# A change to a kernel

A Trainium2 kernel in raw Bass. Each change is traced through the code before it is run; then its result is given, and at the end why.

## The inputs

From the reference program:

~~~python
kernel_name = 'mk_pixart_resid_d4_seqx_r8_f18e18'
~~~

The reference program's inputs, by name, type and shape:

~~~text
x: float32 [4, 512, 128]
ctx_1024: float32 [4, 77, 128]
condB_pt: float32 [4]
condB_tau: float32 [4]
fside_BxS2_0: float32 [4, 77]
_lenS2: int32 [4]
L0_xcond_W_a: float32 [128, 128]
L0_xcond_W_c: float32 [128, 256]
L0_ffn_gw: float32 [128, 32]
L0_ffn_gb: float32 [32]
L0_ffn_w1: float32 [32, 128, 64]
L0_ffn_b1: float32 [32, 64]
L0_ffn_w3: float32 [32, 128, 64]
L0_ffn_b3: float32 [32, 64]
L0_ffn_w2: float32 [32, 64, 128]
L0_ffn_b2: float32 [32, 128]
L0_ffn_sw1: float32 [128, 128]
L0_ffn_sb1: float32 [128]
L0_ffn_sw3: float32 [128, 128]
L0_ffn_sb3: float32 [128]
L0_ffn_sw2: float32 [128, 128]
L0_ffn_sb2: float32 [128]
L1_xcond_Wq: float32 [128, 128]
L1_xcond_bq: float32 [128]
L1_xcond_Wk: float32 [128, 128]
L1_xcond_bk: float32 [128]
L1_xcond_Wv: float32 [128, 128]
L1_xcond_bv: float32 [128]
L1_xcond_Wo: float32 [128, 128]
L1_xcond_bo: float32 [128]
L1_ffn_router_w: float32 [8, 128]
L1_ffn_w1: float32 [8, 128, 512]
L1_ffn_w2: float32 [8, 512, 128]
L2_xcond_Wq: float32 [128, 128]
L2_xcond_bq: float32 [128]
L2_xcond_Wk: float32 [128, 128]
L2_xcond_bk: float32 [128]
L2_xcond_Wv: float32 [128, 128]
L2_xcond_bv: float32 [128]
L2_xcond_Wo: float32 [128, 128]
L2_xcond_bo: float32 [128]
L2_ffn_controller: float32 [128, 16, 4]
L2_ffn_f1: float32 [128, 16, 4, 64]
L2_ffn_f2: float32 [16, 4, 64, 128]
L2_ffn_bias: float32 [16, 4, 64]
L3_xcond_W_a: float32 [128, 128]
L3_xcond_W_c: float32 [128, 256]
L3_ffn_Wr: float32 [128, 8]
L3_ffn_br: float32 [8]
L3_ffn_ln_g: float32 [128]
L3_ffn_ln_b: float32 [128]
L3_ffn_W1: float32 [8, 128, 512]
L3_ffn_b1: float32 [8, 512]
L3_ffn_W2: float32 [8, 512, 128]
L3_ffn_b2: float32 [8, 128]
~~~

## The kernel

This version passes the check below. Parts that the changes do not touch are left out, as marked.

~~~python
import numpy as np
from contextlib import ExitStack
import concourse.bass as bass
from concourse import mybir
BATCH, SEQ, D, KEYS = 4, 512, 128, 77
P = 128
TPC = SEQ // P
NT = BATCH * TPC
E0, F0 = 32, 64
PAIRS = E0 // 2
E1, F1 = 8, 512
FC = F1 // P
# ... lines 13 to 20 left out
REGION = NT * P
# ... lines 22 to 40 left out
WINDOW_ATT, GATED, HEADS_ATT, TOPK, CHOICE = range(5)
LAYERS = [(WINDOW_ATT, 0), (GATED, 0), (HEADS_ATT, 1), (TOPK, 1), (HEADS_ATT, 2), (CHOICE, 2),
          (WINDOW_ATT, 3), (TOPK, 3)]
# ... lines 44 to 46 left out
def build(nc, x_in, small_in, lens_in, w13_in, w2_in, l1w1_in, l1w2_in, f1_in, f2_in, l3w1_in,
# ... lines 48 to 50 left out
    layers = LAYERS[:n_layers]
    ctx = ExitStack()
    with ctx:
# ... lines 54 to 141 left out
        carry = sb("carry", [P, 2 * E1])
# ... lines 143 to 158 left out
        block_row = sb("block_row", [P, 40], i32)
# ... lines 160 to 181 left out
        xs = nc.dram_tensor("rows_in", (E1 * REGION, D), f32).ap()
# ... lines 183 to 210 left out
        def _(pe):
            def mm(out_, lhsT, rhs, start=True, stop=True, **kw):
                return nc.tensor.matmul(out_, lhsT, rhs, start=start, stop=stop, **kw)
            def prep_xt(n):
                bank = claim(pe, 7, ("xt", n))
                pe.wait_ge(sem("xn_ready"), n + 1)
                s, c = divmod(n, BATCH)
                for t in range(TPC):
                    src = XN[:, n % 2, t, :]
                    last = nc.tensor.transpose(bank[:, tile_(t)], src, ident[:])
                last.then_inc(bank_full[7], 1)
# ... lines 222 to 250 left out
            def window_layer(s, l):
                def front(c):
                    n = 4 * s + c
                    prep_xt(n)
                    b = c % 2
                    bank = claim(pe, b, ("sc", s, c))
                    if c == 0:
                        drained(pe, ("Mk", l))
                    drained(pe, ("xt", n))
                    for t in range(TPC):
                        last = mm(bank[:, t * KEYS:(t + 1) * KEYS], XNT[:, tile_(4 * c + t)],
                                  Mk[l][:, c * KEYS:(c + 1) * KEYS])
                    last.then_inc(bank_full[b], 1)
                def back(c):
                    b = 2 + c % 2
                    bank = claim(pe, b, ("eT", s, c))
                    pe.wait_ge(sem(f"probs_ready{s}"), c + 1)
                    for t in range(TPC):
                        last = nc.tensor.transpose(bank[0:KEYS, tile_(t)], sc[:, c % 2, t, :], ident[:])
                    last.then_inc(bank_full[b], 1)
                    b = 4 + c % 2
                    bank = claim(pe, b, ("pre", s, c))
                    if c == 0:
                        drained(pe, ("Vw", l))
                    drained(pe, ("eT", s, c))
                    for t in range(TPC):
                        mm(bank[:, tile_(t)], eT[:, c % 2, tile_(t)], Vw[l][:, c, :], stop=False)
# ... lines 278 to 288 stand in the diff
                    drained(pe, ("xt", 4 * s + c))
                    for t in range(TPC):
                        mm(bank[:, t * E0:(t + 1) * E0], XNT[:, tile_(4 * c + t)], small("gw"), stop=False)
                        last = mm(bank[:, t * E0:(t + 1) * E0], ones_row[:], small("gb"), start=False)
                    last.then_inc(bank_full[7], 1)
                def gatesT(c):
                    bank = claim(pe, 7, ("cwT", s, c))
                    pe.wait_ge(sem("cw_ready"), c + 1)
                    for t in range(TPC):
                        last = nc.tensor.transpose(bank[0:E0, tile_(t)], cw[:, c % 2, t, :], ident[:])
                    last.then_inc(bank_full[7], 1)
                def up(c, i):
                    xc = XNT[:, chunk(c)]
                    w1 = SLOT[0][:, i * P:(i + 1) * P] if i < PAIRS else small("sw1")
                    w3 = SLOT[0][:, 2048 + i * P:2048 + (i + 1) * P] if i < PAIRS else small("sw3")
                    b = i % 2
                    mm(claim(pe, b, ("A", c, i))[:], w1, xc).then_inc(bank_full[b], 1)
                    mm(claim(pe, 2 + b, ("C", c, i))[:], w3, xc).then_inc(bank_full[2 + b], 1)
                    if i < PAIRS:
                        mm(claim(pe, 4 + b, ("G", c, i))[:], pairsel[:, i, :], cw3[:, c % 2, :])\
# ... lines 309 to 319 left out
                def back(c):
                    bank = claim(pe, 7, ("ob", c))
                    drained(pe, ("oT", c))
                    for t in range(TPC):
                        last = nc.tensor.transpose(bank[:, tile_(t)], outT[:, tile_(t)], ident[:])
                    last.then_inc(bank_full[7], 1)
                prep_xt(4 * s)
                logits(0)
                gatesT(0)
                pe.wait_ge(sem("w13_loaded"), 16)
                for c in range(BATCH):
                    drained(pe, ("cwT", s, c))
                    pe.wait_ge(sem("cw3_ready"), c + 1)
                    for i in range(PAIRS + 1):
                        up(c, i)
                        if i == 2 and c:
                            back(c - 1)
                        if c + 1 < BATCH:
                            if i == 5:
                                prep_xt(4 * s + c + 1)
                            if i == 6:
                                logits(c + 1)
# ... lines 342 to 346 left out
                back(BATCH - 1)
            def routing(s, l):
                w = CHOICES[l] * E1
                def logits(c):
                    n = 4 * s + c
                    prep_xt(n)
                    bank = claim(pe, 6, ("rl", s, c))
                    drained(pe, ("xt", n))
                    for t in range(TPC):
                        last = mm(bank[:, t * E1:(t + 1) * E1], XNT[:, tile_(4 * c + t)],
                                  small("rwT" if l == 1 else "wr"), stop=l == 1)
                        if l == 3:
                            last = mm(bank[:, t * E1:(t + 1) * E1], ones_row[:], small("br"), start=False)
                    last.then_inc(bank_full[6], 1)
                def count(c):
                    bank = claim(pe, 5, ("cum", s, c))
                    pe.wait_ge(sem(f"onehot_ready{s}"), c + 1)
                    out_ = bank[:, 0:TPC * w].rearrange("p (t n) -> p t n", t=TPC)
                    mm(out_, tri[:], ohb[:, :, 0:w], stop=False, skip_group_check=True)
                    for t in range(TPC):
                        one = ohb[:, t, 0:w]
                        if t + 1 < TPC:
                            mm(out_[:, t + 1:TPC, :], ones_b[:], one.unsqueeze(1).to_broadcast([P, TPC - 1 - t, w]),
                               start=False, stop=False, skip_group_check=True)
                        last = mm(bank[:, TPC * w:(TPC + 1) * w], ones_b[:], one, start=False,
                                  stop=t == TPC - 1, skip_group_check=True)
                    last.then_inc(bank_full[5], 1)
                return logits, count
            def heads_layer(s, l):
# ... lines 376 to 427 left out
                ahead = layers[s + 1:s + 2] == [(TOPK, 1)]
                logits, count = routing(s + 1, 1)
                prep_xt(4 * s)
                query(0)
                for u in range(FINISH_AT[-1] + 1 if ahead else NT + 4):
# ... lines 433 to 438 left out
                    if u < NT and u % TPC == 2 and u // TPC + 1 < BATCH:
                        prep_xt(4 * s + u // TPC + 1)
# ... lines 441 to 447 left out
                    if ahead and u in LOGITS_AT:
                        logits(LOGITS_AT.index(u))
                    if ahead and u in CHOOSE_AT:
                        count(CHOOSE_AT.index(u))
            def topk_layer(s, l):
# ... lines 453 to 462 left out
                    mm(bank[:], XBT[:, b // 4 % 4, tile_(b % 4)], SLOT[2][:, bass.ds(columns[b], F1)])\
                        .then_inc(bank_full[b % 2], 1)
                def hiddenT(b):
                    bank = claim(pe, 2 + b % 2, ("HT", s, b))
                    drained(pe, ("U", s, b))
                    for f in range(FC):
                        last = nc.tensor.transpose(bank[:, tile_(f)], HS[:, b % 2, tile_(f)], ident[:])
                    last.then_inc(bank_full[2 + b % 2], 1)
                def down(b):
                    k = 4 + b // 4 % 2
                    bank = claim(pe, k, ("Yd", s, b // 4)) if b % 4 == 0 else PS[k]
                    if l == 3:
                        mm(bank[:, tile_(b % 4)], ones_row[:], b2row[:, bass.ds(b2_columns[b], D)], stop=False)
                        pe.wait_ge(sem("relu_done"), FC * (b + 1))
                    else:
                        drained(pe, ("HT", s, b))
                    for f in range(FC):
                        last = mm(bank[:, tile_(b % 4)], HT[:, b % 2, tile_(f)],
                                  SLOT[3][:, bass.ds(columns[b] + f * P, P)], start=f == 0 and l == 1,
# ... lines 482 to 494 stand in the diff
                    pe.wait_ge(sem("b2row_loaded"), 16)
                pe.wait_ge(sem(f"offsets_ready{s}"), 1)
                columns, b2_columns = {}, {}
                rows_in(0)
                for b in range(BLOCKS[l] + 2):
                    if b < BLOCKS[l]:
                        columns[b] = pe.value_load(offs[0:1, 0, b:b + 1], min_val=0, max_val=(E1 - 1) * F1)
                        if l == 3:
                            b2_columns[b] = pe.value_load(offs[0:1, 1, b:b + 1], min_val=0, max_val=(E1 - 1) * D)
                        up(b)
                    if b % 4 == 1 and b // 4 + 1 < GROUPS_OF_BLOCKS[l]:
                        rows_in(b // 4 + 1)
                    if 1 <= b <= BLOCKS[l]:
                        hiddenT(b - 1)
                    if b >= 2:
                        down(b - 2)
            def choice_layer(s):
                def front(c):
                    n = 4 * s + c
                    prep_xt(n)
                    b = c % 2
                    bank = claim(pe, b, ("cl", c))
                    drained(pe, ("xt", n))
                    mm(bank[:], small("ctrl"), XNT[:, chunk(c)]).then_inc(bank_full[b], 1)
# ... lines 519 to 534 left out
                front(0)
                for c in range(BATCH):
                    if c + 1 < BATCH:
                        front(c + 1)
# ... lines 539 to 595 left out
            for s, (kind, l) in enumerate(layers):
# ... lines 597 to 602 left out
                elif kind == TOPK:
# ... lines 604 to 607 left out
        def _(dve):
            v = nc.vector
            counted = {}
            def mark(ins, name="dve_step"):
                ins.then_inc(sem(name), 1)
                counted[name] = counted.get(name, 0) + 1
                dve.wait_ge(sem(name), counted[name])
# ... lines 615 to 662 left out
            def prep_ln(n):
                s, c = divmod(n, BATCH)
                if s and layers[s - 1][0] == TOPK:
                    combine(s - 1, layers[s - 1][1], c)
                if n < 4:
                    dve.wait_ge(sem(f"x_loaded{n}"), 16)
                if n >= 2:
                    full(dve, ("xt", n - 2))
                    kind = layers[(n - 2) // BATCH][0]
                    if kind == CHOICE:
                        full(dve, ("sel", (n - 2) % BATCH, TPC - 1))
                    elif layers[(n - 2) // BATCH] == (TOPK, 1):
                        k = (n - 2) // BATCH
                        dve.wait_ge(sem(f"scattered{k}_{(n - 2) % BATCH}"), 16 * TPC * CHOICES[1])
                layernorm(lambda t: X[:, 4 * c + t, :], lambda t: XN[:, n % 2, t, :], "xn_ready")
            prep_ln(0)
# ... lines 679 to 715 left out
            def window_layer(s, l):
                def masked(c):
                    bank = full(dve, ("sc", s, c))
                    S = sc[:, c % 2]
                    if c >= 2:
                        full(dve, ("eT", s, c - 2))
                    kb = keep[:, c, :].unsqueeze(1).to_broadcast([P, TPC, KEYS])
                    nb = neg[:, c, :].unsqueeze(1).to_broadcast([P, TPC, KEYS])
                    free(v.tensor_tensor(S, bank[:, 0:TPC * KEYS].rearrange("p (t k) -> p t k", t=TPC), kb,
                                         ALU.mult), ("sc", s, c))
                    mark(v.tensor_tensor(S, S, nb, ALU.add))
                    mark(v.tensor_reduce(mx[:, 0:TPC], S, AX, ALU.max))
                    mark(v.tensor_tensor(S, S, mx[:, 0:TPC].unsqueeze(2).to_broadcast([P, TPC, KEYS]),
                                         ALU.subtract), f"masked_ready{s}")
                def normed(c):
                    S = sc[:, c % 2]
                    dve.wait_ge(sem(f"wexp_ready{s}"), c + 1)
                    mark(v.tensor_reduce(red[:, 0:TPC], S, AX, ALU.add))
                    mark(v.reciprocal(red[:, 0:TPC], red[:, 0:TPC]))
                    mark(v.tensor_tensor(S, S, red[:, 0:TPC].unsqueeze(2).to_broadcast([P, TPC, KEYS]), ALU.mult),
                         f"probs_ready{s}")
                def add(c):
                    bank = full(dve, ("pre", s, c))
# ... lines 739 to 754 stand in the diff
                        mark(v.max(v8[:, t, :], src[:, t, 0:w]))
                    mark(v.tensor_copy(r8[:, :, 0:4], v8[:, :, 0:4]))
                    for t in range(TPC):
                        mark(v.match_replace(dst[:, t, :], r8[:, t, :], src[:, t, :], 8.0))
                def route(c):
                    bank = full(dve, ("lg", s, c))
                    view = bank[:, 0:TPC * E0].rearrange("p (t e) -> p t e", t=TPC)
                    mark(v.tensor_reduce(mx[:, 0:TPC], view, AX, ALU.max))
                    free(v.tensor_tensor(s0[:], view, mx[:, 0:TPC].unsqueeze(2).to_broadcast([P, TPC, E0]),
                                         ALU.subtract), ("lg", s, c))
                def choose(c):
                    dve.wait_ge(sem("rexp_ready"), c + 1)
                    mark(v.tensor_reduce(red[:, 0:TPC], s0[:], AX, ALU.add))
                    mark(v.reciprocal(red[:, 0:TPC], red[:, 0:TPC]))
                    mark(v.tensor_tensor(s0[:], s0[:], red[:, 0:TPC].unsqueeze(2).to_broadcast([P, TPC, E0]),
                                         ALU.mult))
                    s4 = s0[:].rearrange("p t (g m) -> p (t g) m", m=4)
                    p6 = pr[:].rearrange("p t g m -> p (t g) m")
                    for a, j, w in ((0, 1, 3), (3, 2, 2), (5, 3, 1)):
# ... lines 774 to 813 left out
                def add(c):
                    bank = full(dve, ("ob", c))
                    free(v.tensor_tensor(X[:, 4 * c:4 * c + 4, :], X[:, 4 * c:4 * c + 4, :],
                                         bank[:].rearrange("p (t n) -> p t n", t=TPC), ALU.add), ("ob", c))
                prep_ln(4 * s)
                route(0)
                choose(0)
                split(0)
                for c in range(BATCH):
                    for i in range(PAIRS + 1):
                        if i == 3 and c:
                            add(c - 1)
                        if c + 1 < BATCH:
                            if i == 3:
                                prep_ln(4 * s + c + 1)
                            if i == 7:
                                route(c + 1)
                            if i == 8:
                                choose(c + 1)
# ... lines 833 to 836 left out
            def routing(s, l):
                nk = CHOICES[l]
                w = nk * E1
                def route(c):
                    bank = full(dve, ("rl", s, c))
                    view = bank[:, 0:TPC * E1].rearrange("p (t e) -> p t e", t=TPC)
                    mark(v.tensor_reduce(mx[:, 0:TPC], view, AX, ALU.max))
                    free(v.tensor_tensor(pb8[:], view, mx[:, 0:TPC].unsqueeze(2).to_broadcast([P, TPC, E1]),
                                         ALU.subtract), ("rl", s, c))
# ... lines 846 to 853 left out
                def choose(c):
# ... lines 855 to 874 left out
                def finish(c):
                    bank = full(dve, ("cum", s, c))
                    mark(v.tensor_tensor(POSA[:, 4 * c:4 * c + 4, 0:w],
                                         bank[:, 0:TPC * w].rearrange("p (t n) -> p t n", t=TPC),
                                         carry[:, 0:w].unsqueeze(1).to_broadcast([P, TPC, w]), ALU.add))
                    free(v.tensor_tensor(carry[:, 0:w], carry[:, 0:w], bank[:, TPC * w:(TPC + 1) * w], ALU.add),
# ... lines 881 to 898 left out
                def norms(c):
                    prep_ln(4 * s + c)
                    if l == 3:
                        layernorm(lambda t: XN[:, (4 * s + c) % 2, t, :], lambda t: XA[:, 4 * c + t, :], "xn2_ready")
                return norms, route, choose, finish
            def heads_layer(s, l):
# ... lines 905 to 921 left out
                def normed(u):
                    bank = full(dve, ("Ot", s, u))
                    view = bank[:].rearrange("p (h r) -> p h r", r=32)
                    mark(v.reciprocal(red[:], view[:, :, DK]))
                    if u:
                        full(dve, ("OT", s, u - 1))
                    free(v.tensor_tensor(On.rearrange("p (h d) -> p h d", h=HEADS), view[:, :, 0:DK],
                                         red[:].unsqueeze(2).to_broadcast([P, HEADS, DK]), ALU.mult),
                         ("Ot", s, u))
                def add(u):
                    bank = full(dve, ("Y", s, u))
                    free(v.tensor_tensor(X[:, u, :], X[:, u, :], bank[:, 0:P], ALU.add), ("Y", s, u))
                dve.wait_ge(sem("zero_stored"), 16)
                prep_ln(4 * s)
                ahead = layers[s + 1:s + 2] == [(TOPK, 1)]
                norms, route, choose, finish = routing(s + 1, 1)
                if ahead:
                    mark(v.memset(carry[:], 0.0))
                for u in range(FINISH_AT[-1] + 1 if ahead else NT + 4):
                    if ahead and u in SHIFT_AT:
                        route(SHIFT_AT.index(u))
                    if ahead and u in CHOOSE_AT:
                        choose(CHOOSE_AT.index(u))
                    if ahead and u in FINISH_AT:
                        finish(FINISH_AT.index(u))
# ... lines 947 to 950 left out
                    if u < NT and u % TPC == 1 and u // TPC + 1 < BATCH:
                        prep_ln(4 * s + u // TPC + 1)
                    if 1 <= u < NT + 1:
                        probsT(u - 1)
                    if 2 <= u < NT + 2:
                        normed(u - 2)
                    if ahead and u in NORMS_AT:
                        norms(NORMS_AT.index(u))
            def topk_layer(s, l):
                def place():
                    rows_n, blocks_n, before = nblk[:, 0, :], nblk[:, 1, :], nblk[:, 2, :]
                    if nk == 2:
                        mark(v.tensor_tensor(rows_n, carry[:, 0:E1], carry[:, E1:w], ALU.add))
                    else:
                        mark(v.tensor_copy(rows_n, carry[:, 0:E1]))
# ... lines 966 to 976 left out
                    mark(v.tensor_scalar(blocks_n, blocks_n, -float(P), float(REGION), ALU.mult, ALU.add))
# ... lines 978 to 980 left out
                    mark(v.tensor_scalar(block_row[:], block_row_f[:], float(E1 * REGION - P), None, ALU.min),
# ... lines 982 to 995 left out
                def hiddenT(b):
                    if l == 3:
                        column = dve.value_load(offs4[0:1, b:b + 1], min_val=0, max_val=(E1 - 1) * FC)
                    bank = full(dve, ("HT", s, b))
                    if b >= 2:
                        n = b - 2
                        if n % 4 == 3:
                            full(dve, ("Yd", s, n // 4))
                        else:
                            dve.wait_ge(sem("down_done"), done_before[l] + n + 1 - (n + 1) // 4)
                    if l == 1:
                        free(v.tensor_copy(HT[:, b % 2, :], bank[:]), ("HT", s, b))
                        return
                    for f in range(FC):
                        v.tensor_scalar(HT[:, b % 2, tile_(f)], bank[:, tile_(f)],
                                        small("b1_3")[:, bass.ds(column + f, 1)], 0.0, ALU.add, ALU.max)\
                            .then_inc(sem("relu_done"), 1)
                    dve.wait_ge(sem("relu_done"), FC * (b + 1))
                    dve.sem_inc(bank_free[turn[("HT", s, b)][0]], 1)
# ... lines 1015 to 1030 stand in the diff
            def choice_layer(s):
                def choose(c):
                    bank = full(dve, ("cl", c))
                    G = SEQ // GRP
                    lg = LGT.rearrange("p (g t) -> p g t", t=GRP)
                    free(v.tensor_tensor(lg, bank[:].rearrange("p (g t) -> p g t", t=GRP),
                                         tie[:].unsqueeze(1).to_broadcast([P, G, GRP]), ALU.add), ("cl", c))
                    mark(v.tensor_reduce(red32[:], lg, AX, ALU.max))
                    if c:
                        full(dve, ("pt", c - 1))
                    mark(v.tensor_tensor(PERM.rearrange("p (g t) -> p g t", t=GRP), lg,
                                         red32[:].unsqueeze(2).to_broadcast([P, G, GRP]), ALU.is_equal),
                         "perm_ready")
                    mark(v.tensor_tensor(XNT[:, chunk(c)].rearrange("p (j m) -> p j m", m=2 * GRP),
                                         PERM.rearrange("p (j m) -> p j m", m=2 * GRP),
                                         parity[:].rearrange("p a t -> p (a t)").unsqueeze(1)
                                         .to_broadcast([P, G // 2, 2 * GRP]), ALU.mult), "pb_ready")
                def blocks(c):
                    bank = full(dve, ("pt", c))
                    for t in range(TPC):
# ... lines 1051 to 1059 left out
                prep_ln(4 * s)
                choose(0)
                for c in range(BATCH):
                    if c + 1 < BATCH:
                        prep_ln(4 * s + c + 1)
                    blocks(c)
                    if c + 1 < BATCH:
                        choose(c + 1)
# ... lines 1068 to 1071 left out
                def add(c):
                    bank = full(dve, ("co", c))
                    free(v.tensor_tensor(X[:, 4 * c:4 * c + 4, :], X[:, 4 * c:4 * c + 4, :],
                                         bank[:].rearrange("p (t n) -> p t n", t=TPC), ALU.add), ("co", c))
# ... lines 1076 to 1084 left out
            for s, (kind, l) in enumerate(layers):
# ... lines 1086 to 1091 left out
                elif kind == TOPK:
# ... lines 1093 to 1095 left out
            if layers[-1][0] == TOPK:
                for c in range(BATCH):
                    combine(len(layers) - 1, layers[-1][1], c)
# ... lines 1099 to 1102 left out
        def _(act):
            a = nc.scalar
            def free(ins, key):
                ins.then_inc(bank_free[turn[key][0]], 1)
            def prep_xt(n):
                bank = full(act, ("xt", n))
                free(a.activation(XNT[:, chunk(n % BATCH)], bank[:], ACT.Copy), ("xt", n))
            act.wait_ge(sem("dist_ready"), 1)
            a.activation(gauss[:], gauss[:], ACT.Exp, scale=-1.0 / DEV_POW).then_inc(sem("gauss_ready"), 1)
            def window_layer(s, l):
                def exps(c):
                    act.wait_ge(sem(f"masked_ready{s}"), c + 1)
                    a.activation(sc[:, c % 2], sc[:, c % 2], ACT.Exp).then_inc(sem(f"wexp_ready{s}"), 1)
                def back(c):
                    bank = full(act, ("eT", s, c))
                    if c >= 2:
                        full(act, ("pre", s, c - 2))
                    free(a.activation(eT[:, c % 2, :], bank[0:KEYS, :], ACT.Copy), ("eT", s, c))
                    bank = full(act, ("pre", s, c))
                    if c:
# ... lines 1123 to 1134 stand in the diff
                    a.activation(s0[:], s0[:], ACT.Exp).then_inc(sem("rexp_ready"), 1)
                def silu(c, i):
                    k = c * (PAIRS + 1) + i
                    bank = full(act, ("A", c, i))
                    if k >= 2:
                        drained(act, ("C", *divmod(k - 2, PAIRS + 1)))
                    b1 = small("b1_0")[:, i:i + 1] if i < PAIRS else small("sb1")
                    free(a.activation(S1[:, k % 2, :], bank[:], ACT.Silu, bias=b1), ("A", c, i))
                def leave(c):
                    bank = full(act, ("oT", c))
                    if c:
                        full(act, ("ob", c - 1))
                    free(a.activation(outT, bank[:], ACT.Identity, bias=small("sb2")), ("oT", c))
                prep_xt(4 * s)
                rexp(0)
                for c in range(BATCH):
                    for i in range(PAIRS + 1):
                        if i == 1 and c:
                            leave(c - 1)
                        silu(c, i)
                        if c + 1 < BATCH:
                            if i == 5:
                                prep_xt(4 * s + c + 1)
# ... lines 1158 to 1160 left out
            def heads_layer(s, l):
# ... lines 1162 to 1177 left out
                def exps(u):
                    for b in range(3):
                        drained(act, ("S", s, u, b))
                    a.activation(PR[:, u % 2], PR[:, u % 2], ACT.Exp).then_inc(sem(f"exp_ready{s}"), 1)
# ... lines 1182 to 1186 left out
                ahead = layers[s + 1:s + 2] == [(TOPK, 1)]
                prep_xt(4 * s)
                query(0)
                for u in range(FINISH_AT[-1] + 1 if ahead else NT + 4):
                    if 2 <= u < NT + 2:
                        heads_out(u - 2)
                    if u < NT and u % TPC == 2 and u // TPC + 1 < BATCH:
                        prep_xt(4 * s + u // TPC + 1)
# ... lines 1195 to 1197 left out
                    if u < NT:
                        exps(u)
                    if 3 <= u < NT + 3:
                        headsT(u - 3)
                    if ahead and u in LOGITS_AT:
                        prep_xt(4 * (s + 1) + LOGITS_AT.index(u))
                    if ahead and u in SHIFT_AT:
                        route_exps(s + 1, SHIFT_AT.index(u))
            def route_exps(s, c):
                drained(act, ("rl", s, c))
                a.activation(pb8[:], pb8[:], ACT.Exp).then_inc(sem(f"rexp_ready{s}"), 1)
            def topk_layer(s, l):
                def rows_in(g):
                    bank = full(act, ("XB", s, g))
                    if g >= 4:
                        full(act, ("U", s, 4 * (g - 4) + 3))
                    if l == 1:
                        ins = a.activation(XBT[:, g % 4, :], bank[:], ACT.Copy)
                    else:
                        ins = a.activation(XBT[:, g % 4, :], bank[:], ACT.Identity, bias=small("lnb"),
                                           scale=small("lng"))
                    free(ins, ("XB", s, g))
                def hidden(b):
                    bank = full(act, ("U", s, b))
                    if b >= 2:
                        full(act, ("HT", s, b - 2))
                    free(a.activation(HS[:, b % 2, :], bank[:], ACT.Gelu if l == 1 else ACT.Copy), ("U", s, b))
                def results(g):
                    bank = full(act, ("Yd", s, g))
                    if g >= 2:
# ... lines 1228 to 1239 stand in the diff
                        hidden(b)
                    if b % 4 == 1 and b // 4 + 1 < GROUPS_OF_BLOCKS[l]:
                        rows_in(b // 4 + 1)
                    if b >= 3 and (b - 3 == BLOCKS[l] - 1 or (b - 3) % 4 == 3):
                        results((b - 3) // 4)
            def choice_layer(s):
                def select(c):
                    for t in range(TPC):
                        bank = full(act, ("sel", c, t))
                        if c == 0 and t == 0 and s:
                            drained(act, ("Y", s - 1, NT - 1))
                        g = (TPC * c + t) * GPT
                        free(a.activation(SELT[:, g:g + GPT, :],
                                          bank[:].rearrange("p (g e) -> p g e", g=GPT), ACT.Copy), ("sel", c, t))
                prep_xt(4 * s)
                for c in range(BATCH):
                    if c + 1 < BATCH:
                        prep_xt(4 * s + c + 1)
                    select(c)
# ... lines 1259 to 1284 left out
            for s, (kind, l) in enumerate(layers):
# ... lines 1286 to 1291 left out
                elif kind == TOPK:
# ... lines 1293 to 1296 left out
        def _(pool):
            g = nc.gpsimd
            counted = [0]
            def mark(ins):
                ins.then_inc(sem("pool_step"), 1)
                counted[0] += 1
                pool.wait_ge(sem("pool_step"), counted[0])
# ... lines 1304 to 1316 left out
            g.iota(region_i[:], [[REGION, E1]], base=-1, channel_multiplier=0).then_inc(sem("iota_done"), 1)
# ... lines 1318 to 1366 left out
            def scatter(s, l, c):
                nk = CHOICES[l]
                pool.wait_ge(sem(f"slots_in_ready{s}"), c + 1)
                if c == 0:
                    pool.wait_ge(sem("zero_stored"), 16)
                for j in range(TPC * nk):
                    t, k = divmod(j, nk)
                    src = XN[:, (4 * s + c) % 2, t, :] if l == 1 else XA[:, 4 * c + t, :]
                    row = slots_in[:, 4 * c + t, k:k + 1].bitcast(u32)
                    g.indirect_dma_start(xs[0:E1 * REGION, :], bass.IndirectOffsetOnAxis(ap=row, axis=0),
                                         src, None).then_inc(sem(f"scattered{s}_{c}"), 16)
            for s, (kind, l) in enumerate(layers):
                after_topk = s > 0 and layers[s - 1][0] == TOPK
                if kind == HEADS_ATT:
                    if after_topk:
                        gather(s - 1, layers[s - 1][1], 0)
                    power()
                    drained(pool, ("KT", l))
                    drained(pool, ("Vc", l))
                    operands(s, l, 0)
                    operands(s, l, 1)
                    for c in range(1, BATCH):
                        if after_topk and c == 1:
                            gather(s - 1, layers[s - 1][1], 1)
                        power()
                        if after_topk and c + 1 < BATCH:
                            gather(s - 1, layers[s - 1][1], c + 1)
                        if c + 1 < BATCH:
                            operands(s, l, c + 1)
                elif kind != TOPK:
# ... lines 1397 to 1409 stand in the diff
                    if s == len(layers) - 1:
                        for c in range(BATCH):
                            gather(s, l, c)
        @block.sync
        def _(sp):
            sp.dma_start(X[:, 0:4, :], x_in[:, 0:4, :]).then_inc(sem("x_loaded0"), 16)
            sp.dma_start(SM[:], small_in).then_inc(sem("small_loaded"), 16)
            sp.dma_start(lens_i[:], lens_in).then_inc(sem("lens_loaded"), 16)
            for c in range(1, BATCH):
                sp.dma_start(X[:, 4 * c:4 * c + 4, :], x_in[:, 4 * c:4 * c + 4, :]).then_inc(sem(f"x_loaded{c}"), 16)
            sp.dma_start(SLOT[0][:], w13_in).then_inc(sem("w13_loaded"), 16)
            sp.dma_start(SLOT[1][:, 0:2048], w2_in).then_inc(sem("w2_loaded"), 16)
            sp.dma_start(SLOT[2][:], l1w1_in).then_inc(sem("up_loaded1"), 16)
            sp.dma_start(SLOT[3][:], l1w2_in).then_inc(sem("down_loaded1"), 16)
            if len(layers) > 2:
                sp.wait_ge(sem("zeros_ready"), 1)
                sp.dma_start(xs_wide, zeros.unsqueeze(1).to_broadcast([P, E1 * REGION // (8 * P), 8 * P]))\
# ... lines 1427 to 1441 stand in the diff
                    load(g)
                for g in range(n_groups):
                    n = min(4, BLOCKS[l] - 4 * g)
                    drained(sp, ("Yd", s, g))
                    sp.dma_start(ys_blocks[:, 4 * g:4 * g + n, :],
                                 YB[:, g % 2, 0:n * P].rearrange("p (b d) -> p b d", d=D))\
                        .then_inc(sem(f"rows_stored{s}_{g % 2}"), 16)
                    if g + 4 < n_groups:
                        load(g + 4)
            if len(layers) > 5:
                full(sp, ("oT", BATCH - 1))
                sp.dma_start(SLOT[0][:], f1_in).then_inc(sem("f1_loaded"), 16)
                sp.dma_start(SLOT[1][:], f2_in).then_inc(sem("f2_loaded"), 16)
            if len(layers) > 3:
                move_rows(3, 1)
            if len(layers) > 7:
                sp.dma_start(SLOT[2][:], l3w1_in).then_inc(sem("up_loaded3"), 16)
                sp.dma_start(SLOT[3][:], l3w2_in).then_inc(sem("down_loaded3"), 16)
                full(sp, ("cd", ES // 8 - 1, 1))
                sp.dma_start(b2row, b2row_in).then_inc(sem("b2row_loaded"), 16)
                move_rows(7, 3)
            last = len(layers) - 1
            for c in range(BATCH):
                if layers[last][0] == TOPK:
                    sp.wait_ge(sem(f"combined{last}"), TPC * CHOICES[layers[last][1]] * (c + 1))
                else:
                    sp.wait_ge(sem("x_final"), 1)
                sp.dma_start(out[:, 4 * c:4 * c + 4, :], X[:, 4 * c:4 * c + 4, :]).then_inc(sem("stored"), 16)
            sp.wait_ge(sem("stored"), 16 * BATCH)
# ... lines 1471 to 1534 left out
~~~

## The check

Each version is built for the chip and then run in the instruction-level simulator with its race detector on. The run must end, and the outputs must be finite and agree with the reference within bounds. A version can fail by a data race, a semaphore race, a deadlock, NaN or inf, wrong values, a read of memory that it has not written, or a refusal by the build. The simulator fills memory that was never written with NaN and refuses most reads of bytes that still belong to an earlier tile.

## Change 1, to the kernel above

~~~diff
--- before.py
+++ after.py
@@ -278,11 +278,18 @@
                         last = mm(bank[:, tile_(t)], XNT[:, tile_(4 * c + t)], small(f"wcT{l}")[:, P:2 * P],
                                   start=False)
                     last.then_inc(bank_full[b], 1)
-                for c in range(BATCH):
-                    front(c)
-                    if c:
-                        back(c - 1)
-                back(BATCH - 1)
+                ahead = layers[s + 1:s + 2] == [(TOPK, 3)]
+                logits, count = routing(s + 1, 3)
+                for i in range(BATCH + (3 if ahead else 1)):
+                    c = i - 3
+                    if ahead and c >= 0:
+                        logits(c)
+                    if i < BATCH:
+                        front(i)
+                    if 1 <= i < BATCH + 1:
+                        back(i - 1)
+                    if ahead and c >= 0:
+                        count(c)
             def gated_layer(s):
                 def logits(c):
                     bank = claim(pe, 7, ("lg", s, c))
@@ -482,13 +489,6 @@
                                   stop=f == FC - 1)
                     last.then_inc(bank_full[k], 1) if b % 4 == 3 or b == BLOCKS[l] - 1 \
                         else last.then_inc(sem("down_done"), 1)
-                if l == 3:
-                    logits, count = routing(s, l)
-                    logits(0)
-                    for c in range(BATCH):
-                        if c + 1 < BATCH:
-                            logits(c + 1)
-                        count(c)
                 pe.wait_ge(sem(f"up_loaded{l}"), 16)
                 pe.wait_ge(sem(f"down_loaded{l}"), 16)
                 if l == 3:
@@ -739,16 +739,30 @@
                     drained(dve, ("pre", s, c))
                     mark(v.tensor_tensor(X[:, 4 * c:4 * c + 4, :], X[:, 4 * c:4 * c + 4, :],
                                          th.rearrange("p (t n) -> p t n", t=TPC), ALU.add), f"x_done{s}")
+                ahead = layers[s + 1:s + 2] == [(TOPK, 3)]
+                norms, route, choose, finish = routing(s + 1, 3)
                 if s:
                     prep_ln(4 * s)
-                for c in range(BATCH):
-                    masked(c)
-                    if c + 1 < BATCH:
-                        prep_ln(4 * s + c + 1)
-                    normed(c)
-                    if c:
-                        add(c - 1)
-                add(BATCH - 1)
+                if ahead:
+                    mark(v.memset(carry[:], 0.0))
+                for i in range(BATCH + (3 if ahead else 1)):
+                    c = i - 3
+                    if ahead and c >= 0:
+                        route(c)
+                    if i < BATCH:
+                        masked(i)
+                    if i + 1 < BATCH:
+                        prep_ln(4 * s + i + 1)
+                    if ahead and c >= 0:
+                        choose(c)
+                    if i < BATCH:
+                        normed(i)
+                    if 1 <= i < BATCH + 1:
+                        add(i - 1)
+                    if ahead and c >= 0:
+                        finish(c)
+                    if ahead and 0 <= c + 1 < BATCH:
+                        norms(c + 1)
             def gated_layer(s):
                 def top4(src, dst, w):
                     for t in range(TPC):
@@ -1015,16 +1029,6 @@
                 nk = CHOICES[l]
                 w = nk * E1
                 cnt_all = cnt.rearrange("p e n -> p (e n)").rearrange("p (t n) -> p t n", t=NT)
-                if l == 3:
-                    norms, route, choose, finish = routing(s, l)
-                    mark(v.memset(carry[:], 0.0))
-                    norms(0)
-                    for c in range(BATCH):
-                        if c + 1 < BATCH:
-                            norms(c + 1)
-                        route(c)
-                        choose(c)
-                        finish(c)
                 place()
                 for b in range(BLOCKS[l]):
                     hiddenT(b)
@@ -1123,12 +1127,19 @@
                         act.wait_ge(sem(f"x_done{s}"), c)
                     ins = a.activation(th, bank[:], ACT.Tanh)
                     free(ins, ("pre", s, c))
-                for c in range(BATCH):
-                    prep_xt(4 * s + c)
-                    exps(c)
-                    if c:
-                        back(c - 1)
-                back(BATCH - 1)
+                ahead = layers[s + 1:s + 2] == [(TOPK, 3)]
+                for i in range(BATCH + (3 if ahead else 1)):
+                    c = i - 3
+                    if ahead and c >= 0:
+                        prep_xt(4 * (s + 1) + c)
+                    if i < BATCH:
+                        prep_xt(4 * s + i)
+                    if ahead and c >= 0:
+                        route_exps(s + 1, c)
+                    if i < BATCH:
+                        exps(i)
+                    if 1 <= i < BATCH + 1:
+                        back(i - 1)
             def gated_layer(s):
                 def rexp(c):
                     drained(act, ("lg", s, c))
@@ -1228,12 +1239,6 @@
                         act.wait_ge(sem(f"rows_stored{s}_{g % 2}"), 16 * (g // 2))
                     n = min(4, BLOCKS[l] - 4 * g) * P
                     free(a.activation(YB[:, g % 2, 0:n], bank[:, 0:n], ACT.Copy), ("Yd", s, g))
-                if l == 3:
-                    prep_xt(4 * s)
-                    for c in range(BATCH):
-                        if c + 1 < BATCH:
-                            prep_xt(4 * s + c + 1)
-                        route_exps(s, c)
                 rows_in(0)
                 for b in range(BLOCKS[l] + 3):
                     if b < BLOCKS[l]:
@@ -1397,13 +1402,12 @@
                     for _k in range(BATCH - (s == 0)):
                         power()
                 else:
-                    norms_ahead = 3 if l == 3 else 2
-                    for c in range(BATCH + norms_ahead):
+                    for c in range(BATCH + 1):
                         if c < BATCH:
                             for _k in range(2 if l == 3 else 1):
                                 power()
-                        if c + 1 >= norms_ahead and c + 1 - norms_ahead < BATCH:
-                            scatter(s, l, c + 1 - norms_ahead)
+                        if c:
+                            scatter(s, l, c - 1)
                     pool.wait_ge(sem(f"slots_ready{s}"), CHOICES[l])
                     for h in range(2):
                         pool.wait_ge(sem(f"rows_stored{s}_{h}"), 16 * ((GROUPS_OF_BLOCKS[l] + 1 - h) // 2))
@@ -1427,15 +1431,18 @@
                     .then_inc(sem("zero_stored"), 16)
             def move_rows(s, l):
                 n_groups = GROUPS_OF_BLOCKS[l]
+                def first_row(g, j):
+                    return sp.value_load(block_row[0:1, 4 * g + j:4 * g + j + 1], min_val=0,
+                                         max_val=E1 * REGION - P)
                 def load(g):
                     if g >= 4:
                         full(sp, ("XB", s, g - 4))
                     for j in range(4):
-                        row = sp.value_load(block_row[0:1, 4 * g + j:4 * g + j + 1], min_val=0,
-                                            max_val=E1 * REGION - P)
+                        row = first_row(g, j) if g else first_rows[j]
                         sp.dma_start(XB[:, g % 4, j, :], xs[bass.ds(row, P), :])\
                             .then_inc(sem(f"rows_loaded{s}_{g}"), 16)
                 sp.wait_ge(sem(f"block_rows_ready{s}"), 1)
+                first_rows = [first_row(0, j) for j in range(4)]
                 for c in range(BATCH):
                     sp.wait_ge(sem(f"scattered{s}_{c}"), 16 * TPC * CHOICES[l])
                 for g in range(min(4, n_groups)):
~~~

### Trace

1. The hunks, in order.
- PE window layer: the loop becomes `range(BATCH + (3 if ahead else 1))`. With `ahead`, it adds `logits(c)` (banks 7 and 6) and `count(c)` (bank 5), with c = i-3.
- PE topk: the l == 3 routing block is removed.
- DVE window layer: adds the memset of `carry`, plus `route`, `choose`, `finish` and `norms` (`mx`, `red`, `pb8`, `ohb`, `POSA`, `XN`, `XA`).
- DVE topk: the same block is removed.
- ACT window layer: adds `prep_xt(4 * (s + 1) + c)` and `route_exps` (`XNT`, `pb8`). The topk block is removed.
- Pool: the scatter lag becomes 1 for both topk layers.
- SP: `first_rows` is loaded before the scatter waits.

2. Where is `ahead` true? `LAYERS[6]` is `(WINDOW_ATT, 3)` and `LAYERS[7]` is `(TOPK, 3)`, so only s=6 qualifies. At s=0 the next layer is GATED, so the loop has 5 trips: front 0..3 and back 0..3, as before. `routing(s + 1, 3)` there only makes closures. `routing` and `route_exps` are defined later in the body than `window_layer`, but before the dispatch loop calls it. Every ahead layer in the full list keeps exactly one copy of the routing.

3. PE order at s=6.
- i=0: front(0), xt 24. i=1: front(1), back(0). i=2: front(2), back(1).
- i=3: logits(0) with xt 28, front(3) with xt 27, back(2), count(0).
- i=4: logits(1), back(3), count(1). i=5: logits(2), count(2). i=6: logits(3), count(3).

Bank 7 therefore serves xt 26, 28, 27, 29, which is out of numeric order. Does ACT agree? Its i=3 runs `prep_xt(4 * (s + 1) + c)` = 28 first and then `prep_xt(4 * s + i)` = 27. It frees the bank in the order PE claims it. The body of `claim` is left out, but the bank and key are its arguments and the other engines look up `turn[key]`. The orders match.

4. Is xn_ready high enough for xt 28? PE waits for 29. DVE at i=2 runs masked(2), prep_ln(27), normed(2), add(1) and then, with c=-1, `if ahead and 0 <= c + 1 < BATCH` gives norms(0), which is prep_ln(28). That LN needs xt 26, issued in PE front(2), and the Pool's power. None of these needs PE trip 3. The later wait of prep_xt(27) is for 28, already reached.

5. XN slots. prep_ln(28) writes slot 0 after `full(dve, ("xt", n - 2))` for 26. prep_ln(29), at the end of DVE i=3, writes slot 1 after xt 27, whose turn follows 28. prep_ln(30) waits for xt 28. The second layernorm reads XN on DVE itself before the next prep_ln. Row copies for l=3 scatter from `XA[:, 4 * c + t, :]`, so an XN slot has no DMA reader to wait for. This closes.

6. XNT chunks. xt 28 overwrites chunk 0, which PE back(0) reads for the `wcT` matmul at i=1. ACT writes only after `full(act, ("xt", 28))`, an increment on a transpose issued in i=3. The Trainium skill's TensorE page states that matmuls complete in program order, so back(0) has finished. Chunk 1 (i=4) follows back(1), chunk 2 (i=5) follows back(2) at i=3, and chunk 3 (i=6) follows back(3) at i=4.

7. X values. norms(i-2) runs in trip i, whereas add(i-1) ran earlier in that trip. So norms(0) at i=2 follows add(0) at i=1; norms(3) at i=5 follows add(3) at i=4. Each X chunk is final when normalised.

8. Bank 5 is shared by pre(1), cum(0), pre(3), cum(1), cum(2), cum(3). Can back(3) block the engine that frees cum(0)? DVE i=3 is route(0), masked(3), choose(0), normed(3), add(2), finish(0), norms(1). add(2) needs pre(2) in bank 4, issued before count(0). finish(0) frees cum(0) without any need of back(3). At i=4, ACT frees pre(3) and then PE claims for cum(1). The frees come from ACT and DVE, but each next claim waits for the previous free, so no two are in flight. Bank 6 carries only `rl` in these trips.

9. Trip 3 across engines.
- PE logits(0) needs ACT's copy of xt 28; just before that ACT has back(1), which waits for x_done ≥ 1, given by add(0).
- DVE route(0) drains rl(0).
- ACT then copies xt 27, which PE issues after logits(0), and runs route_exps(0), then exps(3).
- DVE masked(3) needs sc(3) and eT(1), both available; choose(0) waits for rexp_ready7 ≥ 1, which ACT issues before it waits for masked_ready.
- normed(3) follows exps(3). PE back(2) needs probs_ready 3, given in trip 2, and count(0) needs onehot_ready7 = 1 from choose(0).

There is no cycle. Trip 4: normed(3) gave probs_ready 4, so back(3) runs while DVE does choose(1), then add(3). Trips 5 and 6 only route.

10. Small DVE buffers. route(0) uses `mx`, then masked(3) rewrites it before choose(0). Is the shift finished with it? The reader is the tensor_tensor passed to `free`. That helper is left out on DVE, yet masked itself has a `free` write of S followed by a read of S. The shift writes `pb8`, so its result no longer depends on `mx` unless the unprinted body of choose reads it. `red` is recomputed in normed and waited by `mark`. `pb8` is written by route(1) only after choose(0) waited for the exponential. `ohb` gets its next write in choose(1), after finish(0) waited for cum(0), which reads it.

11. `carry` is zeroed after prep_ln(24), before finish(0) at i=3. Its layer 3 readers are DVE instructions long past. place() of layer 7 comes after finish(3) at i=6, so it sees the full counts.

12. Pool. For l=1 the old loop scattered at c=1..4 with lag 1 and had an empty sixth trip; the new `range(BATCH + 1)` is equal. At l=3, layer 6 gives four powers for LN 24..27. Then the sequence is two powers, two powers, scatter(0), two, scatter(1), two, scatter(2), scatter(3). DVE asks in the order norms(0), finish(0), norms(1), finish(1), norms(2). Scatter(0) waits for finish(0), already before norms(1). The sum is 8 powers for 4 norms of two layernorms. The old lag of 3 would not be needed.

13. SP. `first_rows` reads block_row columns 0..3 after `block_rows_ready{s}`, the same wait as before. `load(0)` uses these values, and the DMAs themselves still come after all scatter waits. Bounds are unchanged, and the closure is assigned before load(0). For g ≥ 1 the loads stay in place. Four live values are few.

14. PSUM flags. count starts bank 5 with one `start=True` and then accumulates, or overwrites clear columns, in the same claim. logits at l=3 closes each tile's bias before the next tile starts. The Trainium skill's PSUM page says a first matmul clears bits, not data, so finished tiles keep their values.

15. Aliases. `XA`, `th`, `POSA` and `ohb` are declared in the left-out lines. XA is now written from i=2 while `sc`, `eT` and `th` are live through trips 3 and 4. Whether their storage overlaps cannot be read here; no printed line shows an overlap.

16. No fault follows from the printed lines. The riskiest new access is the XNT chunk 0 overwrite by xt 28 with the swapped bank 7 turns; `full(act, ("xt", n))` and the matching ACT order close it. The remaining risk is hidden storage sharing around XA. The forecast is a pass.

Verdict before the run: it passes the check (chance of passing: 81 in 100).

### Result

The version passed the check.

## Why change 1 passed

A near version deadlocked:

~~~text
DeadlockException: Deadlock detected!
simulate(): machine quiescent with 13 timeline(s) still parked — deadlock:
  Core 0: PE waits for ACT, ACT waits for PE.
  Core 0: PE is stuck at I-5487 (EventSemaphore, just before kernel.py:220): bank_free7 (Sem115) is 121 and must be >= 122. ACT I-13012 (Activation, kernel.py:1114) would add 1, but ACT is stuck at it; 10 more instructions would add to it.
  Core 0: ACT is stuck at I-13012 (Activation, kernel.py:1114): bank_full7 (Sem107) is 122 and must be >= 123. PE I-5491 (Matmult, kernel.py:220) would add 1, but comes 4 instructions after I-5487, where PE is stuck; 13 more instructions would add to it.
  Core 0: DVE is stuck a
~~~

From that version to this one:

~~~diff
--- before.py
+++ after.py
@@ -284,5 +284,4 @@
                     c = i - 3
                     if ahead and c >= 0:
-                        prep_xt(4 * (s + 1) + c)
                         logits(c)
                     if i < BATCH:
~~~

The easiest thing to break is the one-to-one match between PE's claims of bank 7 and ACT's frees. In `routing`, `logits(c)` already begins with `prep_xt(n)`, where n = 4 * s + c and s is the layer passed in. In trip 3, `logits(0)` therefore claims and fills bank 7 for key `("xt", 28)` once, and `front(3)` does so for 27. ACT copies 28 once and then 27, in the same order.

The near version adds `prep_xt(4 * (s + 1) + c)` before `logits(c)`, so PE claims for 28 twice while ACT has a single copy. The message shows PE waiting for `bank_free7` to go from 121 to 122, and ACT waiting at its `XNT` copy for `bank_full7` to go from 122 to 123. Likely the second claim moved the key's entry in `turn` to the later turn. ACT then waits for the second fill, and PE cannot make it before ACT frees the first. The body of `claim` is not printed, but the two counts fit this.

The deciding rule comes from the code and the message: each claim of a bank needs one matching free, and a key must name one turn. `XNT` chunk 0 is also safe: `back(0)` reads it in trip 1, before the transpose for 28 in trip 3. The TensorE page says matmuls complete in program order.

The trace in hindsight. Step 3 decided it, with step 9: it lists one xt turn per chunk on PE, in the order 26, 28, 27, 29, and finds ACT's copies in the same order. It did not spell out that `logits` itself holds `prep_xt(n)`, the fact the near version turns on.

Step 12 is false in "The old lag of 3": `norms_ahead` was 3, but `scatter(s, l, c + 1 - norms_ahead)` ran chunk c - 2, a lag of 2. Its conclusion stands.

Steps 10, 11 and 15 rested partly on left-out bodies and declarations, and step 13 guessed that four live row values fit. The pass settles in the simulator the cycle question, the `XA` storage doubt and the build's acceptance of those values. It settles nothing about the chip.

To carry over. When a routing stage is moved into another layer's loop, expand each called helper and check that every bank claim has a single key and one matching copy on the freeing engine, in the same order.
